# A change to a kernel

A Trainium2 kernel in raw Bass. Each change is traced through the code before it is run; then its result is given, and at the end why.

## The inputs

The reference program's inputs, by name, type and shape:

~~~text
L0_attn_emb: float32 [4, 1024, 128]
L0_attn_Wa_w: float32 [8, 128, 128]
L0_attn_Wa_b: float32 [8, 128]
L0_attn_Wb_w: float32 [8, 128, 128]
L0_attn_Wb_b: float32 [8, 128]
L0_attn_C_w: float32 [8, 128, 128]
L0_attn_C_b: float32 [8, 128]
L0_attn_D_w: float32 [128, 128]
L0_attn_D_b: float32 [128]
L0_attn_Wout_w: float32 [128, 128]
L0_attn_Wout_b: float32 [128]
L0_attn_hn_g: float32 [8, 128]
L0_attn_hn_b: float32 [8, 128]
L0_attn_head_w: float32 [8]
L0_attn_ffn1_w: float32 [512, 128]
L0_attn_ffn1_b: float32 [512]
L0_attn_ffn2_w: float32 [128, 512]
L0_attn_ffn2_b: float32 [128]
L0_attn_proj_w: float32 [128, 128]
L0_attn_proj_b: float32 [128]
L0_attn_norm_g: float32 [128]
L0_attn_norm_b: float32 [128]
L0_ffn_Wfc_s: float32 [128, 512]
L0_ffn_bfc_s: float32 [512]
L0_ffn_Wproj_s: float32 [512, 128]
L0_ffn_bproj_s: float32 [128]
L0_ffn_Wr: float32 [128, 8]
L0_ffn_Wfc: float32 [8, 128, 512]
L0_ffn_bfc: float32 [8, 512]
L0_ffn_Wproj: float32 [8, 512, 128]
L0_ffn_bproj: float32 [8, 128]
L1_attn_Wq: float32 [128, 128]
L1_attn_bq: float32 [128]
L1_attn_Wk: float32 [128, 128]
L1_attn_bk: float32 [128]
L1_attn_Wv: float32 [128, 128]
L1_attn_bv: float32 [128]
L1_attn_Wo: float32 [128, 128]
L1_attn_bo: float32 [128]
L1_ffn_W1: float32 [512, 128]
L1_ffn_b1: float32 [512]
L1_ffn_W2: float32 [128, 512]
L1_ffn_b2: float32 [128]
~~~

## The kernel

This version passes the check below. Parts that the changes do not touch are left out, as marked.

~~~python
from contextlib import ExitStack
import concourse.bass as bass
from concourse import mybir
F32 = mybir.dt.float32
F32R = mybir.dt.float32r
F16 = mybir.dt.float16
U32 = mybir.dt.uint32
I32 = mybir.dt.int32
ACT = mybir.ActivationFunctionType
ALU = mybir.AluOpType
AX_X = mybir.AxisListType.X
P = 128
EPS = 1e-5
class Steps:
    def __init__(self, eng, sem, apart):
        self.apart = apart
        self.eng, self.sem, self.total, self.turn, self.n = eng, sem, 0, 0, 0
# ... lines 18 to 20 left out
    def wait(self):
        self.eng.wait_ge(self.sem, self.total + self.turn + self.n)
    def link(self, ins):
        self.done(ins)
        self.wait()
# ... lines 26 to 29 left out
        self.total, self.n, self.turn, self.per = self.total + self.n, 0, turn * per, per
    def leave(self, turns):
        assert self.n == self.per
        self.total, self.turn, self.n = self.total + turns * self.per, 0, 0
class Signals:
    def __init__(self, sems, totals, run):
        self.sems, self.totals, self.run = sems, totals, run
    def __getitem__(self, name):
        return self.sems[name]
    def at(self, name, n, m=None):
        if m is None:
            return self.sems[name], self.run * self.totals[name] + n
        return self.sems[name][m], self.run * self.totals[name][m] + n
def macaron_kernel(nc, t):
    E = P
    TOKENS, _ = t["x"].shape
    BATCHES = 4
    TB = 4
    TW = TB * P
    TILES = TOKENS // TW
    BLOCKS = TOKENS // P
    MLPS = t["w_mlp"].shape[0]
    EXPERTS = MLPS - 1
    HC = t["w_mlp"].shape[2] // (2 * P)
    NH = t["wa"].shape[1]
# ... lines 55 to 57 left out
    TOP = 2
# ... lines 59 to 61 left out
    with ExitStack() as ctx:
# ... lines 63 to 66 left out
        bank = [ctx.enter_context(nc.psum_tensor(f"bank{n}", [P, TW], F32)) for n in range(8)]
# ... lines 68 to 70 left out
        X = sb("X", [P, BLOCKS, E])
# ... lines 72 to 88 left out
        at = [0]
# ... lines 90 to 92 left out
        b_up, b_dn, wroute, ba, bb, cb, db = col(MLPS * HC), col(MLPS), col(EXPERTS), col(NH), col(NH), col(NH), col(1)
# ... lines 94 to 100 left out
        neg_half = sb("neg_half", [P, NH * TB])
# ... lines 102 to 111 left out
        before = sb("before", [P, P])
# ... lines 113 to 115 left out
        stats = sb("stats", [P, TB, 6])
# ... lines 117 to 120 left out
        xT_all = sb("xT", [P, TILES, TW])
# ... lines 122 to 132 left out
        x_dma = [sem(f"x_loaded_{n}") for n in range(3)]
        const_ready = sem("const_ready")
        phase_done = sem("phase_done")
# ... lines 136 to 144 left out
        def turn(pe, out, src):
            for b in range(TB):
                ins = nc.tensor.transpose(out[:, b * P:(b + 1) * P], src(b), ident[:])
            return ins
        def blk(ap, b):
            return ap[:, b * P:(b + 1) * P]
        xn_all = spare_all[:].rearrange("p a (b e) -> p (a b) e", b=TB)
# ... lines 152 to 155 left out
        mv_all = sb("mv_all", [P, BLOCKS, 2])
        ve_all = sb("ve_all", [P, BLOCKS])
        rstd_all = sb("rstd_all", [P, BLOCKS])
# ... lines 159 to 172 left out
        UNITS = TOP * TILES
# ... lines 174 to 212 left out
        moe_totals = dict(
            stats_ready=TILES, rstd_ready=TILES, xn_ready=TILES, turned=TILES, xT_ready=TILES, logits_in=TILES, picked=1,
            places_in=1, lead_ready=1, tanh_ready=1, spots_ready=1, marked=UNITS,
            marks_in=UNITS, rows_ready=1, xn_stored=16 * TILES,
# ... lines 217 to 219 left out
            ("xin_in", XIN, 16 * TB), ("up_in", WRING, 16), ("dn_in", WRING, 16), ("y_stored", YOUT, 16))}
        FETCHED, FETCHED_WIDE = 2, TILES
# ... lines 222 to 231 stand in the diff
            return n % 2 if n < HC else n % 3
        def ups_before(n):
# ... lines 234 to 253 left out
        def down_at(n):
            m = n - SHARED_LAG
# ... lines 256 to 273 stand in the diff
                nc.tensor.matmul(bank[6][:, BLOCKS * EXPERTS:], before_r[:], picks_r[:], start=True, stop=True, skip_group_check=True)\
                    .then_inc(s["places_in"], 1)
            def add_marks(u):
                pe.wait_ge(*s.at("marked", u + 1))
                for m in range(TB):
                    ins = nc.tensor.matmul(bank[6][:, TW - COLUMNS:], marks_lo[:, u % 2, m], marks_hi[:, u % 2, m],
                                           start=(u == 0 and m == 0), stop=(u == UNITS - 1 and m == TB - 1), skip_group_check=True)
                ins.then_inc(s["marks_in"], 1)
            def take(j):
# ... lines 283 to 285 left out
                turn(pe, bank[7], lambda b: xin[:, j % XIN, b]).then_inc(s["taken"], 1)
            def up(n):
                k, c, out = n // HC, n % HC, bank[up_bank(n)]
                j = list_of(k)
                if n == 0 and first:
# ... lines 291 to 296 left out
                if j is None:
                    nc.tensor.matmul(out[:], w_shared[:, 0, c * P:(c + 1) * P], xT_all[:, tile_of(k)], start=True, stop=True).then_inc(s["up_done"], 1)
# ... lines 299 to 317 left out
                nc.tensor.matmul(out[:], w_dn(j, 0, c), hid_lo[:, q], start=False, stop=(c == HC - 1)).then_inc(s["down_done"], 1)
            def back(k):
# ... lines 320 to 327 stand in the diff
                if n < STEPS:
                    up(n)
                if down_at(n) is not None:
                    down(down_at(n))
                if list_taken_at(n, 0) is not None:
                    take(list_taken_at(n, 0))
                if back_at(n) is not None:
# ... lines 335 to 354 stand in the diff
                act.wait_ge(raw_in[m % 2], 16 * (m // 2 + 1))
                if m >= WRING:
                    act.wait_ge(wq_stored[m % WRING], 32 * (m // WRING))
                nc.scalar.copy(wr[:, m % WRING, :, 0], halves(stage[:, m % 2])).then_inc(w_hi_ready, 1)
            def evict_shared(k):
                act.wait_ge(*s.at("down_done", (k + 1) * HC))
# ... lines 361 to 369 stand in the diff
                    act.wait_ge(*s.at("up_done", (AHEAD + j - 1) * HC))
                nc.scalar.copy(xh[:, j % 2], bank[7][:]).then_inc(s["x_hi_ready"], 1)
# ... lines 372 to 387 left out
            def step(n):
                k, c = n // HC, n % HC
                if c == 0 and k >= 2 and tile_of(k - 2) is not None:
                    evict_shared(k - 2)
                if n < STEPS:
                    gelu(n)
                if list_taken_at(n, 0) is not None:
                    take(list_taken_at(n, 0))
# ... lines 396 to 406 stand in the diff
                if first and weights_at(n) is not None:
# ... lines 408 to 411 left out
        def late_consts(g, steps):
# ... lines 413 to 422 left out
            steps.link(g.memset(not_first[:], 1.0))
# ... lines 424 to 434 stand in the diff
                    pool.wait_ge(*s.at("xn_stored", 16 * TILES))
# ... lines 436 to 438 left out
                for b in range(TB):
                    n = j * TB + b
# ... lines 441 to 448 stand in the diff
                fetch_rows(j)
# ... lines 450 to 488 left out
        def moe_combine(dve, steps, s, i, ring):
            v = nc.vector
            dve.wait_ge(*s.at("fetched", 16 * TOP * TB * (i // ring + 1), i % ring))
            for k in range(TOP):
                for b in range(TB):
                    n = i * TB + b
                    ins = v.scalar_tensor_tensor(X[:, n], rows_of(i, ring)[:, k, b], gain_of[:, k, n:n + 1], X[:, n], ALU.mult, ALU.add)
                steps.link(ins)
# ... lines 497 to 516 stand in the diff
                fall = falling[:].unsqueeze(1).broadcast_to([P, BLOCKS, EXPERTS])
                dve.wait_ge(*s.at("logits_in", TILES))
# ... lines 519 to 529 left out
                v.tensor_tensor(lead[:], top[:, 0], top[:, 1], ALU.subtract).then_inc(s["lead_ready"], 1)
            def find_spots():
# ... lines 532 to 537 left out
                steps.done(v.tensor_tensor(base, upto, newly, ALU.subtract))
# ... lines 539 to 541 left out
                steps.link(v.tensor_tensor(begins[:], ends[:], blocks_of[:], ALU.subtract))
# ... lines 543 to 563 left out
            def keep_rows():
                dve.wait_ge(*s.at("marks_in", UNITS))
# ... lines 566 to 605 left out
            def split_weights(m):
                dve.wait_ge(w_hi_ready, m + 1)
                dst = wr[:, m % WRING]
                v.tensor_tensor(dst[:, :, 1], halves(stage[:, m % 2]), dst[:, :, 0].bitcast(F32), ALU.subtract).then_inc(w_lo_ready, 1)
            def rest_of_x(j):
# ... lines 611 to 613 left out
                v.tensor_tensor(xl[:, j % 2], bank[7][:], xh[:, j % 2].bitcast(F32), ALU.subtract).then_inc(s["x_lo_ready"], 1)
            def split_hidden(n):
# ... lines 616 to 619 left out
                v.tensor_tensor(hid_lo[:, q], hid[:, n % HC], hid_hi[:, q].bitcast(F32), ALU.subtract).then_inc(s["lo_done"], 1)
# ... lines 621 to 628 left out
            def finish(k):
                dve.wait_ge(*s.at("back_in", k + 1))
                i, j = tile_of(k), list_of(k)
                if j is None:
                    tile = X[:, i * TB:(i + 1) * TB].rearrange("p b e -> p (b e)")
# ... lines 634 to 639 left out
            def step(n):
                k, c = n // HC, n % HC
                if c == 0 and k >= 2 and list_of(k - 2) is not None:
                    evict(k - 2)
                if list_taken_at(n, 1) not in (None, 0):
                    rest_of_x(list_taken_at(n, 1))
                if SHARED <= n < LISTS_END:
                    split_hidden(n)
                if c == 3 and 2 <= k <= LAST_LIST + 1:
                    finish(k - 2)
                if first and c == 3:
                    setup_dve_at(dve, steps, k - AHEAD - 2)
                if n == SHARED + 3 * HC:
                    find_gains()
                if list_taken_at(n, 1) == 0:
# ... lines 655 to 670 stand in the diff
                v.tensor_copy(column_no16[:], column_no[:])
                split_weights(0)
                split_weights(1)
            route()
            if first:
# ... lines 676 to 689 stand in the diff
            finish(LAST_LIST)
            sums_next()
# ... lines 692 to 696 left out
            dve.sem_inc(phase_done, 1)
        def store_xn(sp, s, i):
            sp.wait_ge(*s.at("xn_ready", i + 1))
            sp.dma_start(xs[i * TW:(i + 1) * TW].rearrange("(b p) e -> p b e", p=P), xn_all[:, i * TB:(i + 1) * TB])\
                .then_inc(s["xn_stored"], 16)
        def moe_sp(sp, s, first):
            if not first:
                for i in range(TILES):
                    store_xn(sp, s, i)
            sp.wait_ge(*s.at("table_ready", 1))
            if first:
                for m in range(WRING):
                    sp.wait_ge(wq_stored[m], 32 * len(range(m, EXPERTS, WRING)))
            def load_up(j):
                if j >= WRING:
                    sp.wait_ge(*s.at("up_done", (AHEAD + j - WRING + 1) * HC))
                e = sp.value_load(tab[0:1, j:j + 1], min_val=0, max_val=EXPERTS - 1)
                sp.dma_start(wr[:, j % WRING, 0].rearrange("p l n -> p (l n)").bitcast(F32),
                             wq[bass.ds(e, 1), 0].rearrange("a p n -> p (a n)")).then_inc(s["up_in"][j % WRING], 16)
            def load_dn(j):
                if j >= WRING:
                    sp.wait_ge(*s.at("down_done", (AHEAD + j - WRING + 1) * HC))
                e = sp.value_load(tab[0:1, j:j + 1], min_val=0, max_val=EXPERTS - 1)
                sp.dma_start(wr[:, j % WRING, 1].rearrange("p l n -> p (l n)").bitcast(F32),
                             wq[bass.ds(e, 1), 1].rearrange("a p n -> p (a n)")).then_inc(s["dn_in"][j % WRING], 16)
            def store_y(j):
                sp.wait_ge(*s.at("finished", AHEAD + j + 1))
                sp.dma_start(ys[j * TW:(j + 1) * TW].rearrange("(b p) e -> p b e", p=P),
# ... lines 725 to 755 left out
        def setup_dve_at(dve, steps, piece):
# ... lines 757 to 772 left out
            if piece in (2, 3):
# ... lines 774 to 776 left out
                v.tensor_tensor(half, half, bank[6][:], ALU.subtract).then_inc(setup_dve, 1)
# ... lines 778 to 785 left out
            if piece == 5:
# ... lines 787 to 793 left out
                steps.link(v.scalar_tensor_tensor(t_r[:, 1], flat2, thr[:, 1:2], scratch, ALU.is_gt, ALU.subtract))
# ... lines 795 to 824 left out
        def mix_sems():
            return {k: sem(f"mix_{k}") for k in (
                "stats_ready", "rstd_ready", "xn_ready", "xn_turned", "w_hi_ready", "w_lo_ready", "rows_ready", "x_hi_ready", "x_lo_ready",
                "dx_in", "dx_ready", "ab_in", "ab_out", "hs_ready", "c_in", "o_ready", "ot_in", "o_stats", "p_in",
                "head_rstd", "share_ready", "added", "base_in", "base_out", "z_stats", "z_rstd", "un_ready", "u_ready", "u_in", "uT_ready",
                "f1_in", "f1_out", "f2_in", "hT_ready", "y_in", "tile_done")}
        HEADS = NH * TILES
        MIX_SLOTS = HEADS + NH + 6
# ... lines 833 to 838 stand in the diff
        def mix_take(pe, s, i):
            pe.wait_ge(s["xn_ready"], i + 1)
# ... lines 841 to 847 stand in the diff
                return nc.tensor.matmul(out[:], w[0], xl[:, k], start=False, stop=True)
            def by_token(row, src, w):
                nc.tensor.matmul(bank[6][:], mix_sign, mix_rows[:, row], start=True, stop=False, skip_group_check=True)
                for b in range(TB):
                    ins = nc.tensor.matmul(blk(bank[6], b), blk(src, b), w, start=False, stop=(b == TB - 1), skip_group_check=True)
                return ins
            def turn_head(q):
# ... lines 855 to 857 left out
                turn(pe, bank[5], lambda b: blk(o_sb[:, q % 2], b)).then_inc(s["ot_in"], 1)
            def project_head(q):
# ... lines 860 to 862 left out
                for k, w in enumerate((wa_parts, wb_parts)):
                    if q > 0:
                        pe.wait_ge(s["ab_out"], 2 * q - 1 + k)
# ... lines 866 to 871 left out
            def out_of_head(q):
                if q >= 2:
                    pe.wait_ge(s["share_ready"], q - 1)
                for b in range(TB):
                    ins = nc.tensor.matmul(blk(bank[3 + q % 2], b), blk(o_sb[:, q % 2], b), wz[:, q % NH], start=True, stop=True)
                ins.then_inc(s["p_in"], 1)
# ... lines 878 to 889 left out
            def turn_u(i):
# ... lines 891 to 895 left out
                turn(pe, bank[6], lambda b: u[:, b]).then_inc(s["u_in"], 1)
# ... lines 897 to 920 left out
            for n in range(MIX_SLOTS):
                phase = n % NH
                tile, before_it, two_before = mix_tiles(n)
                if n < HEADS:
                    project_head(n)
                if 0 <= n - 1 < HEADS:
                    c_of_head(n - 1)
                if n == 2:
                    pe.wait_ge(phase_done, 1)
                if 0 <= n - 2 < HEADS:
# ... lines 931 to 946 left out
                if phase == NH - 1 and before_it is not None:
# ... lines 948 to 953 stand in the diff
            w, parts = ((wa[:], wa_parts), (wb[:], wb_parts), (dw, dw_parts))[n]
            nc.scalar.copy(parts[0], w).then_inc(s["w_hi_ready"], 1)
        def mix_normalize(act, s, i):
            act.wait_ge(s["rstd_ready"], i + 1)
            if i > 0:
                act.wait_ge(s["xn_turned"], i)
            for b in range(TB):
# ... lines 961 to 967 stand in the diff
                if q >= 2:
                    act.wait_ge(s["added"], q - 1)
                for b in range(TB):
                    ins = nc.scalar.mul(share[:, q % 2, b], blk(bank[3 + q % 2], b), head_rstd[:, q % 2, b:b + 1])
                ins.then_inc(s["share_ready"], 1)
            def keep_head(q):
# ... lines 974 to 977 left out
                nc.scalar.activation(a_sb[:, q % 2], bank[0][:], ACT.Tanh, bias=ba[:, h:h + 1]).then_inc(s["ab_out"], 1)
                act.wait_ge(s["ab_in"], 2 * q + 2)
                nc.scalar.activation(b_sb[:, q % 2], bank[1][:], ACT.Identity, bias=bb[:, h:h + 1]).then_inc(s["ab_out"], 1)
# ... lines 981 to 985 left out
            def keep_base(i):
# ... lines 987 to 989 left out
                nc.scalar.copy(z[i % 2].rearrange("p b e -> p (b e)"), bank[6][:]).then_inc(s["base_out"], 1)
            def keep_x(i):
                act.wait_ge(s["xn_turned"], i + 1)
                nc.scalar.copy(xh[:, i % 2], bank[7][:]).then_inc(s["x_hi_ready"], 1)
# ... lines 994 to 1014 left out
            for n in range(MIX_SLOTS):
# ... lines 1016 to 1019 left out
                if n < HEADS:
                    keep_head(n)
                if 0 <= n - 3 < HEADS:
# ... lines 1023 to 1032 left out
                    keep_u(before_it)
                if phase == NH - 1 and before_it is not None:
# ... lines 1035 to 1041 stand in the diff
                steps.link(g.tensor_tensor(rstd[:], var_eps[:], neg_half[:, 0:TB], ALU.pow))
                steps.link(g.tensor_tensor(shift[:], mean, rstd[:], ALU.mult))
                return g.tensor_scalar(shift[:], shift[:], -1.0, None, ALU.mult)
            def x_root(i):
                pool.wait_ge(s["stats_ready"], i + 1)
                if i > 0:
                    pool.wait_ge(s["xn_ready"], i)
                root(mv[:, :, 0], mv[:, :, 1], var_eps, rstd, shift_x).then_inc(s["rstd_ready"], 1)
# ... lines 1050 to 1054 left out
            def head_root(q):
# ... lines 1056 to 1060 left out
                steps.link(g.tensor_scalar(head_var[:], o_mv[:, q % 2, :, 1], EPS, None, ALU.add))
                g.tensor_tensor(head_rstd[:, q % 2], head_var[:], neg_half[:, 0:TB], ALU.pow).then_inc(s["head_rstd"], 1)
# ... lines 1063 to 1070 left out
            moe_fetch_first(pool, moe, FETCHED)
            x_root(0)
            for n in range(TB, TOP * TB):
                moe_fetch(pool, moe, 1, n, FETCHED)
            for n in range(MIX_SLOTS):
                phase = n % NH
                tile, before_it, two_before = mix_tiles(n)
                if 0 <= n - 3 < HEADS:
                    add_head(n - 3)
                if 0 <= n - 2 < HEADS:
                    head_root(n - 2)
                if phase == 2 and n // NH + 1 < TILES:
# ... lines 1083 to 1088 stand in the diff
        def mix_combine(dve, steps, moe, i, k):
            if k == 0:
                dve.wait_ge(*moe.at("fetched", 16 * TOP * TB * (i // FETCHED + 1), i % FETCHED))
            for b in range(TB):
                n = i * TB + b
                ins = nc.vector.scalar_tensor_tensor(X[:, n], rows_of(i, FETCHED)[:, k, b], gain_of[:, k, n:n + 1], X[:, n],
                                             ALU.mult, ALU.add)
            steps.link(ins)
            if k == TOP - 1:
                dve.sem_inc(moe["combined"], 1)
        def mix_x_stats(dve, steps, s, i):
            for b in range(TB):
                ins = nc.vector.bn_stats(stats[:, b], X[:, i * TB + b])
            if i > 0:
                dve.wait_ge(s["rstd_ready"], i)
            steps.link(ins)
            for b in range(TB):
                ins = nc.vector.bn_aggr(mv[:, b], stats[:, b])
            ins.then_inc(s["stats_ready"], 1)
        def mix_rest_of_x(dve, s, i):
            dve.wait_ge(s["x_hi_ready"], i + 1)
            nc.vector.tensor_tensor(xl[:, i % 2], bank[7][:], xh[:, i % 2].bitcast(F32), ALU.subtract).then_inc(s["x_lo_ready"], 1)
        def mix_low_parts(dve, s):
            dve.wait_ge(s["rstd_ready"], 1)
# ... lines 1113 to 1119 stand in the diff
                for b in range(TB):
                    ins = v.bn_stats(o_stats[:, b], blk(bank[5], b))
# ... lines 1122 to 1124 left out
                for b in range(TB):
                    ins = v.bn_aggr(o_mv[:, q % 2, b], o_stats[:, b])
                ins.then_inc(s["o_stats"], 1)
            def o_of_head(q):
# ... lines 1129 to 1132 left out
                if q >= 2:
                    dve.wait_ge(s["p_in"], q - 1)
# ... lines 1135 to 1141 left out
            def scan_head(q):
                i, h = divmod(q, NH)
                dve.wait_ge(s["ab_out"], 2 * q + 2)
                if i % 2 == 1 and h == 0:
                    steps.wait()
                first = no_carry[:, 0:1] if i % 2 == 0 else carry[:, h:h + 1]
                v.tensor_tensor_scan(hs[:, q % 2], a_sb[:, q % 2], b_sb[:, q % 2], first, ALU.mult, ALU.add).then_inc(s["hs_ready"], 1)
# ... lines 1149 to 1153 left out
            def find_z_stats(i):
                dve.wait_ge(s["added"], (i + 1) * NH)
                for b in range(TB):
                    ins = v.bn_stats(z_stats[:, b], z[i % 2][:, b])
# ... lines 1158 to 1167 left out
            def add_to_x(i):
                dve.wait_ge(s["y_in"], i + 1)
                tile = X[:, i * TB:(i + 1) * TB]
                v.tensor_tensor(tile, bank[6][:].rearrange("p (b e) -> p b e", b=TB), tile, ALU.add).then_inc(s["tile_done"], 1)
            steps.link(v.memset(no_carry[:], 0.0))
            rows_at = (zrow[0:2], projb_row[0:2])
            v.tensor_scalar(mix_sign, ident[0:2, 1:2].broadcast_to([2, P]), 2.0, -1.0, ALU.mult, ALU.add)
            for k in range(2):
                ins = v.tensor_copy(mix_hi[:, k], rows_at[k])
            steps.link(ins)
            for k in range(2):
                ins = v.scalar_tensor_tensor(mix_rows[:, k].rearrange("r (b e) -> r b e", e=P),
                                             rows_at[k].unsqueeze(1).broadcast_to([2, TB, P]), ident[0:2, 1:2],
                                             mix_hi[:, k].bitcast(F32).unsqueeze(1).broadcast_to([2, TB, P]), ALU.mult, ALU.subtract)
            ins.then_inc(s["rows_ready"], 1)
            all_stored(dve, moe)
            for n in range(MIX_SLOTS):
# ... lines 1185 to 1187 left out
                if phase in (add_at, add_at + 1) and n // NH + 1 < TILES:
                    mix_combine(dve, steps, moe, tile + 1, phase - add_at)
# ... lines 1190 to 1195 left out
                if 0 <= n - 1 < HEADS:
                    o_of_head(n - 1)
                    carry_head(n - 1)
                if n < HEADS:
                    scan_head(n)
                if 0 <= n - 2 < HEADS:
                    head_stats(n - 2)
                if phase == add_at + 1 and n // NH + 1 < TILES:
                    mix_x_stats(dve, steps, s, tile + 1)
                if phase == 3 and before_it is not None:
# ... lines 1206 to 1211 stand in the diff
        PER_BATCH = SEQ // P
        HALF = LH * HD * HD // 2
# ... lines 1214 to 1244 left out
        def l1_sems():
            ln = ("stats_ready", "rstd_ready", "xn_ready", "xn_turned")
# ... lines 1247 to 1255 left out
        def l1_take(pe, s, i, n, out):
            pe.wait_ge(s["xn_ready"][n], i + 1)
            turn(pe, out, lambda b: ln_xn[n][:, b]).then_inc(s["xn_turned"][n], 1)
        def l1_pe(pe, s):
# ... lines 1260 to 1265 left out
            def ff_up(i, n):
                pe.wait_ge(s["x_lo"][n], i + 1)
                for c in range(HC):
                    out = bank[ff_up_bank[n][c % 2]]
                    if c == 1 and n == 0 and i == 0:
                        pe.wait_ge(phase_done, 3)
# ... lines 1272 to 1298 left out
            def ff_back(i, n):
# ... lines 1300 to 1302 left out
                turn(pe, bank[ff_back_bank[n]], lambda b: blk(ff_yT[n], b)).then_inc(s["back_in"][n], 1)
# ... lines 1304 to 1308 left out
            def project(i, k):
                out = bank[(4, 6)[k % 2]]
                if k == V:
                    pe.wait_ge(s["xT_ready"], i + 1)
# ... lines 1313 to 1350 left out
            for beat in range(BEATS):
# ... lines 1352 to 1356 left out
                turned = chunk_at(beat - 1)
# ... lines 1358 to 1389 left out
        def l1_normalize(act, s, i, n):
            act.wait_ge(s["rstd_ready"][n], i + 1)
# ... lines 1392 to 1396 left out
            ins.then_inc(s["xn_ready"][n], 1)
        def l1_act(act, s, moe):
            def keep_x(i, n):
                act.wait_ge(s["xn_turned"][n], i + 1)
                if n == 1:
                    nc.scalar.copy(xT, bank[4][:]).then_inc(s["xT_ready"], 1)
                else:
                    nc.scalar.copy(ff_hi[n], bank[ff_turn_bank[n]][:]).then_inc(s["x_hi"][n], 1)
# ... lines 1405 to 1418 left out
            def keep_projection(i, k):
# ... lines 1420 to 1423 left out
                else:
                    nc.scalar.copy(la_tok[i % 2][k].rearrange("p b e -> p (b e)"), src).then_inc(s["proj_out"], 1)
            def keep_y(i):
# ... lines 1427 to 1429 left out
                nc.scalar.copy(yT_la[:], bank[3][:]).then_inc(s["yT_out"], 1)
# ... lines 1431 to 1462 left out
        def l1_pool(pool, steps, s, moe):
# ... lines 1464 to 1471 left out
            def root(i, n):
                pool.wait_ge(s["stats_ready"][n], i + 1)
                steps.link(g.tensor_scalar(ln_ve[n][:], ln_mv[n][:, :, 1], EPS, None, ALU.add))
                if i > 0:
                    pool.wait_ge(s["xn_ready"][n], i)
                steps.link(g.tensor_tensor(ln_rstd3[n][:], ln_ve[n][:], neg_half[:, 0:TB], ALU.pow))
                steps.link(g.tensor_tensor(ln_shift[n][:], ln_mv[n][:, :, 0], ln_rstd3[n][:], ALU.mult))
                g.tensor_scalar(ln_shift[n][:], ln_shift[n][:], -1.0, None, ALU.mult).then_inc(s["rstd_ready"][n], 1)
# ... lines 1480 to 1511 left out
        def l1_stats(dve, steps, s, i, n):
            if i > 0:
                dve.wait_ge(s["rstd_ready"][n], i)
# ... lines 1515 to 1519 left out
            ins.then_inc(s["stats_ready"][n], 1)
        def l1_rest_of_x(dve, s, i, n):
            dve.wait_ge(s["x_hi"][n], i + 1)
            nc.vector.tensor_tensor(ff_lo[n], bank[ff_turn_bank[n]][:], ff_hi[n].bitcast(F32), ALU.subtract).then_inc(s["x_lo"][n], 1)
# ... lines 1524 to 1602 left out
        def l1_sp(sp, s):
            x_out = t["out"].rearrange("(n p) d -> p n d", p=P)
            for i in range(TILES):
                sp.wait_ge(s["tile_done"][2], i + 1)
                sp.dma_start(x_out[:, i * TB:(i + 1) * TB], X[:, i * TB:(i + 1) * TB]).then_inc(stored, 16)
            sp.wait_ge(stored, 16 * TILES)
        moe_s = [Signals(moe_sems, moe_totals, run) for run in range(2)]
        mix_s = [mix_sems()]
# ... lines 1611 to 1614 left out
        def _(sp):
            x_in = t["x"].rearrange("(n p) d -> p n d", p=P)
            def load_raw(e):
                if e >= 2:
                    sp.wait_ge(w_lo_ready, e - 1)
                sp.dma_start(stage[:, e % 2], t["w_mlp"][e + 1]).then_inc(raw_in[e % 2], 16)
            def store_parts(e):
                sp.wait_ge(w_lo_ready, e + 1)
                for h in range(2):
                    sp.dma_start(wq[e, h], wr[:, e % WRING, h].rearrange("p l n -> p (l n)").bitcast(F32))\
                        .then_inc(wq_stored[e % WRING], 16)
            sp.dma_start(X[:, 0:TB], x_in[:, 0:TB]).then_inc(x_dma[0], 16)
            sp.dma_start(cols[:], t["cols"]).then_inc(cols_dma, 16)
            sp.dma_start(X[:, TB:4 * TB], x_in[:, TB:4 * TB]).then_inc(x_dma[1], 16)
            sp.dma_start(X[:, 4 * TB:BLOCKS], x_in[:, 4 * TB:]).then_inc(x_dma[2], 16)
            sp.dma_start(w_shared[:].rearrange("p h n -> p (h n)"), t["w_mlp"][0]).then_inc(shared_in, 16)
            load_raw(0)
            load_raw(1)
            sp.dma_start(rows[:], t["rows"].partition_broadcast(P)).then_inc(early_dma, 16)
            for dst, name in early_loads:
                sp.dma_start(dst[:], t[name]).then_inc(early_dma, 16)
            for i in range(TILES):
                store_xn(sp, moe_s[0], i)
# ... lines 1638 to 1642 left out
            for dst, name in late_loads:
                sp.dma_start(dst[:], t[name]).then_inc(c_dma, 16)
# ... lines 1645 to 1651 stand in the diff
        def _(pool):
            steps = Steps(pool, pool_steps_sem, waits_apart)
            g = nc.gpsimd
            g.memset(neg_half[:], -0.5).then_inc(const_ready, 1)
# ... lines 1656 to 1665 left out
            g.memset(ones[:], 1.0 / P).then_inc(const_ready, 1)
            g.memset(every[:], 1.0).then_inc(const_ready, 1)
# ... lines 1668 to 1674 stand in the diff
        @block.tensor
        def _(pe):
            pe.wait_ge(const_ready, CONSTS_FIRST)
# ... lines 1678 to 1684 stand in the diff
        @block.scalar
        def _(act):
# ... lines 1687 to 1693 stand in the diff
        @block.vector
        def _(dve):
# ... lines 1696 to 1698 left out
            def mix_sums():
                for k in range(TOP):
                    mix_combine(dve, steps, moe_s[0], 0, k)
                mix_x_stats(dve, steps, mix_s[0], 0)
            def mix_rest():
                dve.wait_ge(c_dma, LATE)
                mix_low_parts(dve, mix_s[0])
                mix_rest_of_x(dve, mix_s[0], 0)
            def l1_sums():
                moe_combine(dve, steps, moe_s[1], 0, FETCHED_WIDE)
# ... lines 1709 to 1715 stand in the diff
            l1_dve(dve, steps, l1_s, moe_s[1])
def kernel(**inputs):
# ... lines 1718 to 1721 left out
    HC, W = a["L0_ffn_Wfc_s"].shape[1] // P, P
# ... lines 1723 to 1749 left out
~~~

## The check

Each version is built for the chip and then run in the instruction-level simulator with its race detector on. The run must end, and the outputs must be finite and agree with the reference within bounds. A version can fail by a data race, a semaphore race, a deadlock, NaN or inf, wrong values, a read of memory that it has not written, or a refusal by the build. The simulator fills memory that was never written with NaN and refuses most reads of bytes that still belong to an earlier tile. The race detector takes semaphore waits and drains, with what follows from them, as order. Queue order serves between TensorE's matmuls and transposes, except in the row-tile case below; on another engine it does not order a compute instruction's write after an earlier compute instruction's read, whatever the distance. It also counts as data races, when nothing orders them, two engines on one PSUM bank and 32-partition quadrant, reads included; two matmuls from different row tiles of one tiling mode into one bank and quadrant; and two Pool instructions in which different Q7 cores both read or both write the same 16 partitions, the cores being counted from each operand's start partition. A wait on an engine's compute instruction covers its earlier compute instructions. Most reads of SBUF or PSUM bytes last written under another tensor's name are refused, padding included.

## Change 1, to the kernel above

~~~diff
--- before.py
+++ after.py
@@ -222,10 +222,11 @@
         moe_totals["fetched"] = [16 * TOP * TB * TILES // FETCHED] * FETCHED + [0] * (FETCHED_WIDE - FETCHED)
         moe_sems = {k: [sem(f"moe_{k}_{m}") for m in range(len(n))] if isinstance(n, list) else sem(f"moe_{k}")
                     for k, n in moe_totals.items()}
-        FIRST_MARKS = HC + 2
-        ROWS_AT = FIRST_MARKS + 2 * (UNITS - 1) // 3 + 2
-        def units_at(n):
-            return [u for u in range(UNITS) if FIRST_MARKS + 2 * u // 3 == n]
+        FIRST_MARKS = [HC + 2, 2 * HC]
+        def rows_at(s):
+            return FIRST_MARKS[s.run] + 2 * (UNITS - 1) // 3 + 2
+        def units_at(s, n):
+            return [u for u in range(UNITS) if FIRST_MARKS[s.run] + 2 * u // 3 == n]
         def weights_at(n):
             return n // 2 if n % 2 == 0 and 2 <= n // 2 < EXPERTS else None
         def up_bank(n):
@@ -256,18 +257,40 @@
             return m if 0 <= m < SHARED else n - LAG if SHARED + LAG <= n < STEPS + LAG else None
         def hi_by_dve(n):
             return SHARED <= n < LISTS_END and n % HC == 1
+        def find_stats(dve, steps, s, i):
+            if i > 0:
+                dve.wait_ge(*s.at("stats_ready", i))
+            for b in range(TB):
+                ins = nc.vector.bn_stats(stats[:, b], X[:, i * TB + b])
+            steps.link(ins)
+            for b in range(TB):
+                ins = nc.vector.bn_aggr(mv_all[:, i * TB + b], stats[:, b])
+            ins.then_inc(s["stats_ready"], 1)
+        def find_rstd(pool, steps, s, i):
+            tile = slice(i * TB, (i + 1) * TB)
+            pool.wait_ge(*s.at("stats_ready", i + 1))
+            steps.link(nc.gpsimd.tensor_scalar(ve_all[:, tile], mv_all[:, tile, 1], EPS, None, ALU.add))
+            nc.gpsimd.tensor_tensor(rstd_all[:, tile], ve_all[:, tile], neg_half[:, 0:TB], ALU.pow).then_inc(s["rstd_ready"], 1)
+        def normalize_for_route(dve, s, i):
+            dve.wait_ge(*s.at("rstd_ready", i + 1))
+            for n in range(i * TB, (i + 1) * TB):
+                ins = nc.vector.tensor_scalar(xn_all[:, n], X[:, n], mv_all[:, n, 0:1], rstd_all[:, n:n + 1], ALU.subtract, ALU.mult)
+            ins.then_inc(s["xn_ready"], 1)
+        def turn_for_route(pe, s, i):
+            pe.wait_ge(*s.at("xn_ready", i + 1))
+            if i >= 2:
+                pe.wait_ge(*s.at("xT_ready", i - 1))
+            turn(pe, bank[i % 2], lambda b: xn_all[:, i * TB + b]).then_inc(s["turned"], 1)
+        def copy_for_route(act, s, i):
+            act.wait_ge(*s.at("turned", i + 1))
+            nc.scalar.copy(xT_all[:, i], bank[i % 2][:]).then_inc(s["xT_ready"], 1)
+        def find_logits(pe, s, i):
+            pe.wait_ge(*s.at("xT_ready", i + 1))
+            for b in range(TB):
+                n = i * TB + b
+                ins = nc.tensor.matmul(bank[2][:, n * EXPERTS:(n + 1) * EXPERTS], blk(xT_all[:, i], b), wroute, start=True, stop=True)
+            ins.then_inc(s["logits_in"], 1)
         def moe_pe(pe, s, first, turn_next):
-            def turn_for_route(i):
-                pe.wait_ge(*s.at("xn_ready", i + 1))
-                if i >= 2:
-                    pe.wait_ge(*s.at("xT_ready", i - 1))
-                turn(pe, bank[5 - i % 2], lambda b: xn_all[:, i * TB + b]).then_inc(s["turned"], 1)
-            def find_logits(i):
-                pe.wait_ge(*s.at("xT_ready", i + 1))
-                for b in range(TB):
-                    n = i * TB + b
-                    ins = nc.tensor.matmul(bank[2][:, n * EXPERTS:(n + 1) * EXPERTS], blk(xT_all[:, i], b), wroute, start=True, stop=True)
-                ins.then_inc(s["logits_in"], 1)
             def find_places():
                 pe.wait_ge(*s.at("picked", 1))
                 nc.tensor.matmul(bank[6][:, 0:BLOCKS * EXPERTS], every_r[:], picks_r[:], start=True, stop=True, skip_group_check=True)
@@ -320,8 +343,6 @@
                 pe.wait_ge(*blocks_out(s, k))
                 if k > 0:
                     pe.wait_ge(*s.at("finished", k))
-                if k == 0:
-                    pe.wait_ge(*s.at("xT_ready", TILES))
                 turn(pe, bank[5], lambda b: blk(y_f[k % 2], b)).then_inc(s["back_in"], 1)
             def step(n):
                 k, c = n // HC, n % HC
@@ -335,20 +356,29 @@
                     back(back_at(n))
                 if first and c == 3:
                     setup_pe_at(pe, k - AHEAD - 2)
-            turn_for_route(0)
-            for i in range(TILES):
-                if i + 1 < TILES:
-                    turn_for_route(i + 1)
-                find_logits(i)
-            for n in range(HC - 1):
-                step(n)
-            find_places()
-            step(HC - 1)
+            if first:
+                turn_for_route(pe, s, 0)
+                for i in range(TILES):
+                    if i + 1 < TILES:
+                        turn_for_route(pe, s, i + 1)
+                    find_logits(pe, s, i)
+                for n in range(HC - 1):
+                    step(n)
+                find_places()
+                step(HC - 1)
+            else:
+                for n in range(2):
+                    step(n)
+                turn_for_route(pe, s, TILES - 1)
+                find_logits(pe, s, TILES - 1)
+                for n in range(2, HC):
+                    step(n)
+                find_places()
             for n in range(HC, STEPS + TAIL):
                 if n == STEPS + HC:
                     turn_next()
                 step(n)
-                for u in units_at(n - 1):
+                for u in units_at(s, n - 1):
                     add_marks(u)
         def moe_act(act, s, first, parts_next, normalize_next):
             def split_weights(m):
@@ -361,9 +391,6 @@
                 if k >= 2:
                     act.wait_ge(*s.at("back_in", k - 1))
                 nc.scalar.activation(y_f[k % 2], bank[3 + k % 2][:], ACT.Identity, bias=b_dn[:, 0:1]).then_inc(s["tiles_out"], 1)
-            def copy_for_route(i):
-                act.wait_ge(*s.at("turned", i + 1))
-                nc.scalar.copy(xT_all[:, i], bank[5 - i % 2][:]).then_inc(s["xT_ready"], 1)
             def take(j):
                 act.wait_ge(*s.at("taken", j + 1))
                 if j >= 2:
@@ -396,11 +423,13 @@
                 if n == SHARED + 2 * HC:
                     act.wait_ge(*s.at("lead_ready", 1))
                     nc.scalar.activation(half_tanh[:], lead[:], ACT.Tanh, scale=0.5).then_inc(s["tanh_ready"], 1)
-            for i in range(TILES):
-                copy_for_route(i)
-                if first and i in (4, 6):
+            for i in range(TILES if first else 0):
+                copy_for_route(act, s, i)
+                if i in (4, 6):
                     split_weights(i // 2 - 2)
             for n in range(STEPS + TAIL):
+                if not first and n == 2:
+                    copy_for_route(act, s, TILES - 1)
                 if n == STEPS + HC:
                     normalize_next()
                 step(n)
@@ -424,11 +453,6 @@
             g.memset(not_first[:, :, 0:1], 0.0).then_inc(const_ready, 1)
         def moe_pool(pool, steps, s, first):
             g = nc.gpsimd
-            def find_rstd(i):
-                tile = slice(i * TB, (i + 1) * TB)
-                pool.wait_ge(*s.at("stats_ready", i + 1))
-                steps.link(g.tensor_scalar(ve_all[:, tile], mv_all[:, tile, 1], EPS, None, ALU.add))
-                g.tensor_tensor(rstd_all[:, tile], ve_all[:, tile], neg_half[:, 0:TB], ALU.pow).then_inc(s["rstd_ready"], 1)
             def fetch_rows(j):
                 if j == 0:
                     pool.wait_ge(*s.at("rows_ready", 1))
@@ -441,8 +465,8 @@
                     g.indirect_dma_start(out=xin[:, j % XIN, b], out_offset=None, in_=xs,
                                          in_offset=bass.IndirectOffsetOnAxis(ap=list_row[:, n:n + 1], axis=0))\
                         .then_inc(s["xin_in"][j % XIN], 16)
-            for i in range(TILES):
-                find_rstd(i)
+            for i in range(TILES) if first else [TILES - 1]:
+                find_rstd(pool, steps, s, i)
             if first:
                 late_consts(g, steps)
             for j in range(LISTED):
@@ -497,20 +521,6 @@
             dve.sem_inc(s["combined"], 1)
         def moe_dve(dve, steps, s, first, sums_next, rest_next):
             v = nc.vector
-            def find_stats(i):
-                if i > 0:
-                    dve.wait_ge(*s.at("stats_ready", i))
-                for b in range(TB):
-                    ins = v.bn_stats(stats[:, b], X[:, i * TB + b])
-                steps.link(ins)
-                for b in range(TB):
-                    ins = v.bn_aggr(mv_all[:, i * TB + b], stats[:, b])
-                ins.then_inc(s["stats_ready"], 1)
-            def normalize(i):
-                dve.wait_ge(*s.at("rstd_ready", i + 1))
-                for n in range(i * TB, (i + 1) * TB):
-                    ins = v.tensor_scalar(xn_all[:, n], X[:, n], mv_all[:, n, 0:1], rstd_all[:, n:n + 1], ALU.subtract, ALU.mult)
-                ins.then_inc(s["xn_ready"], 1)
             def route():
                 by_token = bank[2][:, 0:BLOCKS * EXPERTS].rearrange("p (n e) -> p n e", e=EXPERTS)
                 of_rank = lambda a: a.unsqueeze(2).broadcast_to([P, BLOCKS, EXPERTS])
@@ -655,16 +665,18 @@
                     rest_of_x(0)
             if first:
                 dve.wait_ge(x_dma[0], 16)
-            find_stats(0)
-            if first:
+                find_stats(dve, steps, s, 0)
                 dve.wait_ge(x_dma[1], 16)
-            find_stats(1)
-            for i in range(TILES):
-                normalize(i)
-                if i + 2 < TILES:
-                    if first and i + 2 == TB:
-                        dve.wait_ge(x_dma[2], 16)
-                    find_stats(i + 2)
+                find_stats(dve, steps, s, 1)
+                for i in range(TILES):
+                    normalize_for_route(dve, s, i)
+                    if i + 2 < TILES:
+                        if i + 2 == TB:
+                            dve.wait_ge(x_dma[2], 16)
+                        find_stats(dve, steps, s, i + 2)
+            else:
+                find_stats(dve, steps, s, TILES - 1)
+                normalize_for_route(dve, s, TILES - 1)
             if first:
                 v.tensor_copy(before_r[:], before[:])
                 v.tensor_copy(every_r[:], every[:])
@@ -676,14 +688,14 @@
                 dve.wait_ge(const_ready, CONSTS)
             find_spots()
             for n in range(HC, (LAST_LIST + 2) * HC + 1):
-                if n == ROWS_AT:
+                if n == rows_at(s):
                     keep_rows()
                 step(n)
                 if first and weights_at(n) is not None:
                     split_weights(weights_at(n))
-                for u in units_at(n):
+                for u in units_at(s, n):
                     mark(u)
-                if n == ROWS_AT:
+                if n == rows_at(s):
                     find_experts()
                     find_biases()
                     find_stores()
@@ -833,6 +845,9 @@
         BASE, TAKE, UN, REST_X, DX, TURN_U = 2, 4, 5, 5, 6, 6
         DOWN_AT, H_AT, Y_AT, ADD_X = (1, 2), 3, 4, 5
         FETCH_LEAD = 3
+        STATS_AHEAD, NORM_AHEAD, TURN_AHEAD, LOGITS_AHEAD = (HEADS + k for k in (2, 3, 4, 5))
+        def tile_ahead(n, begin):
+            return n - begin if 0 <= n - begin < TILES - 1 else None
         def mix_tiles(n):
             i = n // NH
             return [j if 0 <= j < TILES else None for j in (i, i - 1, i - 2)]
@@ -841,7 +856,7 @@
             if i >= 3:
                 pe.wait_ge(s["hT_ready"], i - 2)
             turn(pe, bank[7], lambda b: xn[:, b]).then_inc(s["xn_turned"], 1)
-        def mix_pe(pe, s):
+        def mix_pe(pe, s, after):
             def project(out, w, k):
                 nc.tensor.matmul(out[:], w[0], xh[:, k], start=True, stop=False)
                 nc.tensor.matmul(out[:], w[1], xh[:, k], start=False, stop=False)
@@ -948,6 +963,12 @@
                     up(before_it, 0)
                 if phase == 0 and two_before is not None:
                     up(two_before, 1)
+                if tile_ahead(n, TURN_AHEAD) is not None:
+                    if n == TURN_AHEAD:
+                        pe.wait_ge(s["ab_out"], 2 * HEADS)
+                    turn_for_route(pe, after, tile_ahead(n, TURN_AHEAD))
+                if tile_ahead(n, LOGITS_AHEAD) is not None:
+                    find_logits(pe, after, tile_ahead(n, LOGITS_AHEAD))
         def mix_high_parts(act, s, n):
             if n == 0:
                 act.wait_ge(c_dma, LATE)
@@ -961,7 +982,7 @@
                 ins = nc.scalar.activation(xn[:, b], X[:, i * TB + b], ACT.Identity, bias=shift_x[:, b:b + 1],
                                            scale=rstd[:, b:b + 1])
             ins.then_inc(s["xn_ready"], 1)
-        def mix_act(act, s):
+        def mix_act(act, s, after):
             def share_head(q):
                 act.wait_ge(s["head_rstd"], q + 1)
                 act.wait_ge(s["p_in"], q + 1)
@@ -1035,7 +1056,9 @@
                     gelu(before_it, 0)
                 if phase == 0 and two_before is not None:
                     gelu(two_before, 1)
-        def mix_pool(pool, steps, s, moe):
+                if tile_ahead(n, TURN_AHEAD) is not None:
+                    copy_for_route(act, after, tile_ahead(n, TURN_AHEAD))
+        def mix_pool(pool, steps, s, moe, after):
             g = nc.gpsimd
             def root(mean, var, var_eps, rstd, shift):
                 steps.link(g.tensor_scalar(var_eps[:], var, EPS, None, ALU.add))
@@ -1083,6 +1106,8 @@
                     x_root(tile + 1)
                 if phase == 3 and before_it is not None:
                     z_root(before_it)
+                if tile_ahead(n, STATS_AHEAD) is not None:
+                    find_rstd(pool, steps, after, tile_ahead(n, STATS_AHEAD))
                 for m in ((2 * n, 2 * n + 1) if n < FETCH_LEAD else (n + FETCH_LEAD,)):
                     if m < (TILES - 2) * TOP * TB:
                         moe_fetch(pool, moe, 2 + m // (TOP * TB), m % (TOP * TB), FETCHED)
@@ -1113,7 +1138,7 @@
             dve.wait_ge(s["w_hi_ready"], 3)
             for w, parts in ((wa[:], wa_parts), (wb[:], wb_parts), (dw, dw_parts)):
                 nc.vector.tensor_tensor(parts[1], w, parts[0].bitcast(F32), ALU.subtract).then_inc(s["w_lo_ready"], 1)
-        def mix_dve(dve, steps, s, moe):
+        def mix_dve(dve, steps, s, moe, after):
             v = nc.vector
             def head_stats(q):
                 dve.wait_ge(s["ot_in"], q + 1)
@@ -1206,6 +1231,12 @@
                     find_z_stats(before_it)
                 if phase == UN and before_it is not None:
                     u_of(before_it)
+                if tile_ahead(n, NORM_AHEAD) is not None:
+                    if n == NORM_AHEAD:
+                        dve.wait_ge(s["p_in"], HEADS)
+                    normalize_for_route(dve, after, tile_ahead(n, NORM_AHEAD))
+                if tile_ahead(n, STATS_AHEAD) is not None:
+                    find_stats(dve, steps, after, tile_ahead(n, STATS_AHEAD))
             dve.wait_ge(s["tile_done"], TILES)
             dve.sem_inc(phase_done, 1)
         CHUNKS = BLOCKS
@@ -1645,7 +1676,6 @@
             sp.dma_start(ys[LEAST * TW:], t["x"][0:(LISTED - LEAST) * TW]).then_inc(ys_filled, 16)
             sp.wait_ge(ys_filled, 16)
             moe_sp(sp, moe_s[0], True)
-            sp.wait_ge(phase_done, 2)
             moe_sp(sp, moe_s[1], False)
             l1_sp(sp, l1_s)
         @block.gpsimd
@@ -1668,7 +1698,7 @@
             pool.wait_ge(const_ready, 8)
             g.affine_select(before[:], every[:], [[1, P]], ALU.is_ge, 0.0, base=-1, channel_multiplier=-1).then_inc(const_ready, 1)
             moe_pool(pool, steps, moe_s[0], True)
-            mix_pool(pool, steps, mix_s[0], moe_s[0])
+            mix_pool(pool, steps, mix_s[0], moe_s[0], moe_s[1])
             pool.wait_ge(phase_done, 2)
             moe_pool(pool, steps, moe_s[1], False)
             l1_pool(pool, steps, l1_s, moe_s[1])
@@ -1678,7 +1708,7 @@
             pe.wait_ge(cols_dma, 16)
             moe_pe(pe, moe_s[0], True, lambda: mix_take(pe, mix_s[0], 0))
             pe.wait_ge(c_dma, LATE)
-            mix_pe(pe, mix_s[0])
+            mix_pe(pe, mix_s[0], moe_s[1])
             pe.wait_ge(phase_done, 2)
             moe_pe(pe, moe_s[1], False, lambda: l1_take(pe, l1_s, 0, 0, bank[ff_turn_bank[0]]))
             l1_pe(pe, l1_s)
@@ -1687,7 +1717,7 @@
             steps = Steps(act, act_steps_sem, waits_apart)
             act.wait_ge(cols_dma, 16)
             moe_act(act, moe_s[0], True, lambda n: mix_high_parts(act, mix_s[0], n), lambda: mix_normalize(act, mix_s[0], 0))
-            mix_act(act, mix_s[0])
+            mix_act(act, mix_s[0], moe_s[1])
             act.wait_ge(phase_done, 2)
             moe_act(act, moe_s[1], False, lambda n: None, lambda: l1_normalize(act, l1_s, 0, 0))
             l1_act(act, l1_s, moe_s[1])
@@ -1709,7 +1739,7 @@
                 l1_stats(dve, steps, l1_s, 0, 0)
             moe_dve(dve, steps, moe_s[0], True, mix_sums, mix_rest)
             dve.wait_ge(phase_done, 1)
-            mix_dve(dve, steps, mix_s[0], moe_s[0])
+            mix_dve(dve, steps, mix_s[0], moe_s[0], moe_s[1])
             dve.wait_ge(phase_done, 2)
             moe_dve(dve, steps, moe_s[1], False, l1_sums, lambda: l1_rest_of_x(dve, l1_s, 0, 0))
             dve.wait_ge(phase_done, 3)
~~~

### Trace

1. The hunks in order.
 - Constants: `FIRST_MARKS` becomes `[HC + 2, 2 * HC]`. `rows_at(s)` and `units_at(s, n)` now depend on the run.
 - Shared helpers: `find_stats`, `find_rstd`, `normalize_for_route`, `turn_for_route`, `copy_for_route` and `find_logits` move out. The turns go from `bank[5 - i % 2]` to `bank[i % 2]`; logits stay in `bank[2]`.
 - `back`: the wait on `xT_ready` at k == 0 goes.
 - `moe_pe`: run 0 keeps its order. Run 1 does steps 0 and 1, then turn and logits of tile TILES-1, steps 2..HC-1, then `find_places`.
 - `moe_act`: run 1 copies only tile TILES-1, at n == 2.
 - `moe_pool`, `moe_dve`: run 1 handles only the last tile; marks and rows use the per-run slots.
 - Mix: `*_AHEAD` slots after HEADS. PE, ACT, Pool and DVE do tiles 0..TILES-2 of the next run, touching `stats`, `mv_all`, `ve_all`, `rstd_all`, `xn_all`, `xT_all`, banks 0, 1, 2.
 - SP: `sp.wait_ge(phase_done, 2)` goes. Callers pass `moe_s[1]`.

2. Sizes. `if i in (4, 6)` calls `split_weights(0)` and `split_weights(1)`, both needed by DVE, so TILES is at least 7; TILES = 8 fits BATCHES = 4. `TURN_U` = 6 is a phase, so NH is at least 7; take NH = 8. Then HEADS = 64 and MIX_SLOTS = 78 (slots 0..77). `c == 3` is used, so HC is at least 4.
 Ahead slots for tiles 0..6: stats 66..72, normalize 67..73, turn 68..74, logits 69..75. All lie below 78, so no increment is lost.

3. Is X final when its statistics are taken? `ADD_X` is 5 for `two_before`, so tile 6 is added at slot 8*8 + 5 = 69 and tile 7 at slot 77. Stats of tile 6 run at 72. For that, `dve.wait_ge(*s.at("stats_ready", i))` waits for 8 + 6 = 14, given by tile 5's `bn_aggr` at slot 71, which follows the add at 69 on DVE. That wait covers it. Tile 5 was added at 61. Tile 7 is left to run 1, and `dve.wait_ge(s["tile_done"], TILES)` closes it.

4. Semaphore counts. In run 1 `at` gives 1*8 + n. Tiles 0..6 bring `stats_ready`, `rstd_ready`, `xn_ready`, `turned`, `xT_ready` and `logits_in` to 15; the last tile brings each to 16. Each has one incrementing engine. DVE at slot 67 normalizes tile 0, waiting for `rstd_ready` 9, which Pool issues at slot 66 after DVE's stats at 66. In slot 67 DVE issues normalize before stats of tile 1; Pool's `rstd_ready` 9 needs neither, so there is no cycle here.

5. Banks in the mix tail. Heads use bank 0 and 1; PE waits `ab_out` 2*HEADS = 128 before the first ahead turn, which covers the ACT reads in `keep_head`. Later turns into the same bank wait for `xT_ready` i - 1, the copy of tile i - 2. Logits wait for `xT_ready`. Which banks the FFN of the mix uses is left out, as is what shares bytes with `spare_all` and `xT_all`; `p_in` >= HEADS before the first `xn_all` write suggests the sharing is handled with the heads. Nothing more can be settled there.

6. SP without the phase wait. `store_xn` waits for each `xn_ready` (9, 10, ...), so it reads finished tiles. The loads that follow wait for `table_ready` of run 1, which DVE can only produce after routing, hence after its own `phase_done` wait. The removed wait is replaced on that path.

7. Run 0 with the new turn banks. Tile 7 turns into bank 1. `find_logits(7)` waits for `xT_ready` 8, so all copies have read banks 0 and 1 before step(0) writes bank 0 and step(1) writes bank 1. This closes.

8. Run 1 with the same banks. The order on PE is now:
 `for n in range(2): step(n)` then `turn_for_route(pe, s, TILES - 1)`.
 `up(n)` takes `out = bank[up_bank(n)]`, and `up_bank` returns `n % 2 if n < HC else n % 3`. So up(0) writes bank 0 and up(1) writes bank 1. Before them, bank 1's last user was the turn of tile 5, copied out before `xT_ready` 14, and bank 0's was tile 6, whose logits waited for 15. These writes are safe.
 Then tile 7 turns into `bank[7 % 2]` = bank 1, all four 128-column blocks on all 128 partitions. That is exactly what up(1) has just filled and what ACT's `gelu(1)` must read. Does PE wait for `gelu(1)` first?

9. The waits before that turn are `pe.wait_ge(*s.at("xn_ready", i + 1))` (16) and `pe.wait_ge(*s.at("xT_ready", i - 1))` (8 + 6 = 14).
 - `xT_ready` 14 is the copy of tile 5 in the mix phase, before `gelu(1)` on ACT. It says nothing of `gelu(1)`.
 - `xn_ready` 16 is DVE's normalize of tile 7. It follows `stats_ready` 16 and Pool's `rstd_ready` 16. Neither printed chain waits on ACT's steps of run 1.
 - ACT issues step(0), step(1), then `copy_for_route` at n == 2. The copy follows `gelu(1)` on ACT, but it is itself after the turn; `find_logits(7)` waits for `xT_ready` 16 only after the turn was issued. The order exists too late.

10. Could step(0) or step(1) hold PE back? `down_at(n)` is `n - SHARED_LAG` for the shared ones. The value of the lag and the waits of `down` are left out. With lag 1, down(0) could require only `gelu(0)`; a larger lag issues no down in these steps. Only lag 0 would make down(1) wait for `gelu(1)`, which would defeat the purpose of a lag. The hidden waits in up(1) stand before up(1)'s own matmul, so they cannot cover the reader of its result. If TILES were odd, the turn would use bank 0 against `gelu(0)`, which a lag of 1 could cover; 8 is the size indicated.

11. Time usually favours `gelu(1)`, since stats, power and normalize of tile 7 take their own while. The detector counts waits, not time. The PE write against the ACT read in bank 1 is unordered. The Trainium skill's PSUM page says two engines on one bank and quadrant at once raise a collision error, and that guarding must be by semaphore. Before the change the turns used banks 5 and 4, so they never met up's banks.

12. The remaining places. up(2) and up(3) come after `find_logits(7)` and so after its copy. They write banks 0 and 1, leaving bank 2's logits until `find_places`, which waits for `picked`, after DVE has read them. `back(0)`'s removed wait guarded bank 5 against a turn, and bank 5 no longer holds turns. Marks of run 1 start at 2*HC on both DVE (slot n) and PE (slot n - 1 inside step n), so they agree. For 16 units and HC = 4 the rows slot is 8 + 10 + 2 = 20 against 18 in run 0, a delay of HC - 2. Whether a list is taken before then is left out.

13. Weighing. The printed lines close the statistics, counts and SP paths. The fault that stands is at the start of run 1: the turn of tile 7 writes bank 1 with no wait on ACT's `gelu(1)` reading the same bank. It is there on every schedule as missing order, whatever the timing. The forecast is a data race in PSUM, unless a left-out lag of zero covers it.

Verdict before the run: it fails with a data race (chance of passing: 13 in 100).

### Result

The version failed with a data race.

~~~text
PsumBankConflict: PSUM bank conflict (core 0): PE WRITE(bank1) and the earlier Activation READ(bank1) both use PSUM bank 1, partitions 0-31, and nothing orders them: the earlier instruction is Activation instruction #765 and engine PE is only synchronized with Activation instructions through #763.
Prior Instruction I-11614 : ACT Activation wait:S[moe_up_done]>=126 out=[dt.float32@hid_set+512:[[2048, 128], [1, 512]]] in=[dt.float32@bank1_set:[[512, 128], [1, 512]], dt.float32@cols_sb_set+1:[[106, 128], [1, 1]], 1, 0] func=ActivationFunctionType.Gelu_apprx_tanh  update:S[moe_gelu_done]++1
Current Instruction I-7410 :  PE Matmult wait:S[moe_xT_ready]>=14 out=[dt.float32@bank1_set:[[512, 128], [1, 128]]] in=[dt.float32@ident_set:[[128, 128], [1, 128]], dt.float32@spare_all_set+3584:[[4096, 128], [1, 128]]] start_tensor_calc=True stop_tensor_calc=True is_transpose=True tile_size=(128, 128) tile_position=(0, 0) 
~~~

## Trying a fix

Steps 8 and 9 found it. I-7410 is tile 7's turn into bank 1, waiting only for `xT_ready` 14; I-11614 is `gelu(1)`, ACT #765, while PE has seen #763. The repair tried here orders that turn after `gelu_done` 2 of run 1.

~~~diff
--- before.py
+++ after.py
@@ -370,4 +370,5 @@
                 for n in range(2):
                     step(n)
+                pe.wait_ge(*s.at("gelu_done", 2))
                 turn_for_route(pe, s, TILES - 1)
                 find_logits(pe, s, TILES - 1)
~~~

The gelu's own increment raises `gelu_done`, so count 2 of the run puts the turn after both reads. ACT issues steps 0 and 1 before it needs the turn at n == 2, so no cycle arises. The left-out total likely counts one increment per step; the semaphore's name is taken from the message. The remaining risk is a later fault in run 1, around the delayed marks or in bytes shared with `spare_all`. It weighs less than the closed fault. Chance of passing: 82 in 100.

The patched version passed the check.

The run bears out the cause: with count 2 required, `gelu(1)` has read bank 1 before the turn. A chip did not run it. The patch cures the fault with no more order than a turn kept in bank 1 at that place needs; that turn can no longer overlap `gelu(1)`. "waiting only for `xT_ready` 14" is false: `xn_ready` 16 is waited for too. The total of `gelu_done` was guessed at a left-out line; the pass fits it.

## Why change 1 failed

The rule comes from the check: two engines on one PSUM bank and quadrant need an order made by waits or drains, and a wait on the older users of a bank does not by itself supply one against its newest reader.

Before the change, the routing turns used banks 5 and 4, and every one of them and every logit matmul preceded `step(0)`, the last logits waiting for all copies.

A chip is exposed too (not run). Overlap raises `PSUM_COLLISION` and mostly spoils the read, by the Trainium skill's PSUM page; a turn that lands first replaces the values that gelu needs.

The trace in hindsight. The forecast was right. Steps 8 and 9 decided it, and both hold.

Steps 2, 8 and 10 rested on TILES = 8. The source offset 3584 is 7 * 512, tile 7, and the printed wait of 14 is 8 + 6, so the message agrees. The NH = 8 of step 2, on which the slots and head counts of steps 2 to 5 rest, is not confirmed by the printed lines. Step 12's HC = 4 fits the `hid_set` row of 2048 elements, 4 * 512.

Step 10 left the lag open; the message shows that no wait in steps 0 and 1 had brought PE to #765. Steps 5 and 12 left FFN banks, shared bytes and the rows slot to unprinted lines; the patched version keeps those parts and passed. It also leaves out the wait that the change removed from `back`, in line with step 12: bank 5 no longer holds routing turns.

To carry over. When a prologue's PSUM write is moved behind the first steps of a pipelined loop, list which bank each of those steps fills and check that the moved write, where it goes to one of those banks, is ordered after the last access that another engine makes to that bank for those steps, directly or through other waits, and not only after the older users in its own semaphore chain.
